# A change to a kernel

A Trainium2 kernel in raw Bass for eight cores. Each change is traced through the code before it is run; then its result is given, and at the end why.

## The inputs

The reference program's inputs, by name, type and shape, before any split over the cores:

~~~text
L0_attn_x: float32 [4, 4096, 1024]
L0_attn_w_down_q: float32 [512, 1024]
L0_attn_w_down_kv: float32 [512, 1024]
L0_attn_w_up_q: float32 [1024, 512]
L0_attn_w_up_k: float32 [1024, 512]
L0_attn_w_up_v: float32 [1024, 512]
L0_attn_w_out: float32 [1024, 1024]
L0_attn_ln_scale: float32 [1024]
L0_attn_ln_bias: float32 [1024]
L0_ffn_attention_mask: float32 [4, 1, 4096, 4096]
L0_ffn_position_ids: int32 [4, 4096]
L0_ffn_router_w: float32 [1024, 1]
L0_ffn_router_b: float32 [1]
L0_ffn_wq: float32 [1024, 1024]
L0_ffn_wk: float32 [1024, 1024]
L0_ffn_wv: float32 [1024, 1024]
L0_ffn_wo: float32 [1024, 1024]
L0_ffn_w1: float32 [1024, 4096]
L0_ffn_w2: float32 [4096, 1024]
L0_ffn_ln1: float32 [1024]
L0_ffn_ln2: float32 [1024]
~~~

## The kernel

This version passes the check below. Parts that the changes do not touch are left out, as marked.

~~~python
import numpy as np
import ml_dtypes
import concourse.bass as bass
import concourse.mybir as mybir
from concourse.bass_core_rust import IndirectOffsetOnAxis
F32 = mybir.dt.float32
BF16 = mybir.dt.bfloat16
I32 = mybir.dt.int32
AF = mybir.ActivationFunctionType
ALU = mybir.AluOpType
AXX = mybir.AxisListType.X
C0G = 0.7978845608028654
# ... lines 13 to 15 left out
S, SQ, D, C, F = 4096, 2048, 1024, 512, 4096
NP = 8
NT = S // 128
NQT = SQ // 128
NBLK = S // 512
NQB = SQ // 512
DC, CC = D // 128, C // 128
KSEL, KC = 512, 511
NKC = S // 128
NU = NP * NQB
NS = NU * NKC
# ... lines 27 to 32 stand in the diff
    t = np.arange(S, dtype=np.float64)[perm]
# ... lines 34 to 60 left out
CONST_SPECS = [
# ... lines 62 to 70 left out
        self.last = None
    def up(self, sem):
        self.n[sem.name] = self.n.get(sem.name, 0) + 1
        self.k += 1
        self.last = (sem, self.n[sem.name])
        return sem, 1
class Side:
    def __init__(self, head, ffn, proj, outp):
        self.head = head
        self.ffn, self.proj, self.outp = ffn, proj, outp
        self.pair, self.due, self.done = 0, [], -1
# ... lines 82 to 96 stand in the diff
                if end:
# ... lines 98 to 104 left out
    def units(self):
        while self.due:
            u = self.due.pop(0)
            if u == NU - NQB:
                for _ in self.ffn:
                    yield
                self.ffn_open = False
            if u >= NU - NQB:
                yield from self.outp(u - (NU - NQB))
            self.done = u
    def run(self):
        for _ in self.head:
            yield
        while True:
            yield from self.units()
            ran = False
            for end in self.ffn:
                ran = True
                if end is None:
                    yield from self.fill()
                    continue
                yield
                if end:
                    break
            else:
                self.ffn_open = False
# ... lines 131 to 137 stand in the diff
                        if end:
                            break
                    else:
                        self.open.discard(p)
            if not ran:
                yield
# ... lines 144 to 169 stand in the diff
    "a_bh a_bt a_c a_ex a_fex a_fl a_h a_ht a_own a_r a_r1 a_rm a_sin a_th a_un a_zt dA0 dA1 dA2 dA3 dBS dBX "
# ... lines 171 to 177 stand in the diff
    def ein(name, shape, dt=F32):
# ... lines 179 to 184 left out
    wdq_t = ein("wdq_t", [D, C]); wdkv_t = ein("wdkv_t", [D, C])
    wuq_t = ein("wuq_t", [C, D]); wuk_t = ein("wuk_t", [C, D]); wuv_t = ein("wuv_t", [C, D])
    wo_t = ein("wo_t", [D, D])
    g2_in = ein("g2", [128, DC]); b2_in = ein("b2", [128, DC])
    rw_in = ein("rw", [D]); rb_in = ein("rb", [1])
# ... lines 190 to 192 left out
    cst = {nm: ein(nm, sh, dt) for nm, sh, dt in CONST_SPECS}
# ... lines 194 to 204 left out
    ckv = sb("ckv", [128, CC, S], BF16)
    cq = sb("cq", [128, CC, SQ], BF16)
# ... lines 207 to 212 left out
    r_q = sb("r_q", [128, 512], BF16)
    r_s = sb("r_s", [128, 512], BF16)
# ... lines 215 to 221 left out
    rln, r12, nmr, w_pm = (den[:, NT * k:NT * k + NT] for k in range(4))
# ... lines 223 to 229 left out
    idbf = sb("idbf", [128, 128], BF16)
# ... lines 231 to 233 left out
    before = sb("before", [32, 32], BF16)
    small = sb("small", [128, 7], F32)
    g2c = sb("g2c", [128, DC], F32)
    b2c = sb("b2c", [128, DC], F32)
    b2bf = sb("b2bf", [128, DC], BF16)
    vb = sb("vb", [128, 2 * CC], F32)
    rbc = sb("rbc", [128, 1], F32)
    mv = sb("mv", [128, NT, 2], F32)
# ... lines 242 to 252 left out
    stc = sb("stc", [128, 4, 8], F32)
    rm = sb("rm", [128, 4, 3], F32)
    FKB = 66
    FA = sb("FA", [128, FKB * 512], BF16)
    def fb(kb, n):
        return FA[:, int(kb * 512):int(kb * 512) + n]
    def ff(kb, n):
        return FA[:, int(kb * 512):int(kb * 512) + 2 * n].bitcast(F32)
    def fi(kb, n):
        return FA[:, int(kb * 512):int(kb * 512) + 2 * n].bitcast(I32)
    xb = [ff(kb, D) for kb in (0, 4, 8, 12, 56, 60)]
    hb_ = [fb(16 + 2 * j, D) for j in range(2)]
    ht = [fb(20 + 8 * j, DC * 512).rearrange("p (c t) -> p c t", c=DC) for j in range(2)]
    wdkv = fb(36, DC * C).rearrange("p (c o) -> p c o", c=DC)
    wdq = fb(44, DC * C).rearrange("p (c o) -> p c o", c=DC)
    rwb = ff(52, D)
    skv = pt.rearrange("p r q -> p (r q)").bitcast(F32).rearrange("p (c o) -> p c o", c=DC)
    sq = kt.rearrange("p a t -> p (a t)").bitcast(F32).rearrange("p (c o) -> p c o", c=DC)
    ukv, uq = (cq[:, 2 * k:2 * k + 2, :].rearrange("p a t -> p (a t)").rearrange("p (c o) -> p c o", c=DC) for k in range(2))
# ... lines 272 to 287 left out
    fcos, fsin = ff(24, 512), ff(26, 512)
# ... lines 289 to 293 left out
    hn = fb(60, D)
    th, tw, tz = ff(62, 512), ff(64, 512), fi(60, 512)
    tzf = ff(60, 512)
    fq = [fb(36 + 2 * j, 512) for j in range(2)]
    fk = [fb(37 + 2 * j, 512) for j in range(2)]
# ... lines 299 to 304 stand in the diff
    x1t = fb(28, DC * 512).rearrange("p (c t) -> p c t", c=DC)
    h1g = fb(36, 8 * 512).rearrange("p (c t) -> p c t", c=8)
    w1s = [fb(44 + 2 * j, DC * 128).rearrange("p (c f) -> p c f", c=DC) for j in range(4)]
# ... lines 308 to 317 left out
    e10, e5, e11 = small[:, 3:4], small[:, 4:5], small[:, 5:6]
    pcol1, invb, sgnb = small[:, 0:1], small[:, 1:2], small[:, 2:3]
    PS = nc.alloc_psum_tensor("PS", [128, 2048], F32).ap()
    PA = nc.alloc_psum_tensor("PA", [128, 512], F32).ap()
    PB = nc.alloc_psum_tensor("PB", [128, 512], F32).ap()
    PG = nc.alloc_psum_tensor("PG", [128, 1024], F32).ap()
    gb = [PG[:, 0:512], PG[:, 512:1024]]
    tpb = [PS[:, 0:512].bitcast(BF16), PS[:, 512:1024].bitcast(BF16)]
    cb = [PS[:, 1024:1536], PS[:, 1536:2048], PA, PB]
# ... lines 327 to 330 left out
    def unit(u):
        return u // NQB, u % NQB
    sem = {n: nc.alloc_semaphore(n) for n in SEMS}
# ... lines 334 to 339 stand in the diff
        def bank(key=None):
            k = t.k
            if k >= 2:
                e.wait_ge(sem["v_turn"], k - 1)
# ... lines 344 to 380 left out
                e.wait_ge(sem["dUB"], 48)
# ... lines 382 to 389 left out
        def outp(qb):
            e.wait_ge(sem["dWO"], 16)
            e.wait_ge(sem[f"dOT{qb % 2}"], 16 * (qb // 2 + 1))
            e.wait_ge(sem["v_ot"], NU - NQB + qb + 1)
            for c in range(4):
                for hb in range(2):
                    b = bank(("op", qb, c, hb))
                    for pr in range(NP):
                        src = ot[qb % 2][:, pr, c * 128:(c + 1) * 128] if pr < NP - 1 else o_buf(NU - NQB + qb)[:, c * 128:(c + 1) * 128]
# ... lines 399 to 403 left out
        def ffn():
# ... lines 405 to 447 left out
                e.wait_ge(sem["v_oh"], it + 1)
# ... lines 449 to 458 left out
            e.wait_ge(sem["v_dig"], 1)
# ... lines 460 to 470 left out
                e.wait_ge(sem["v_hn"], c + 1)
# ... lines 472 to 484 left out
                    e.wait_ge(sem["v_turn"], TURN[("hn", c)])
# ... lines 486 to 508 left out
            for fp in range(NP):
                for kc in range(4):
# ... lines 511 to 517 stand in the diff
                        yield True
                    yield None
                if fp + 1 < NP:
# ... lines 521 to 535 left out
                for kc in range(4):
# ... lines 537 to 539 left out
                    if kc == 1:
# ... lines 541 to 547 stand in the diff
                    b = bank(("fo", qn, c))
                    if c == 0:
                        e.wait_ge(sem[f"dWS{qn % 2}"], 160 + 16 * (qn // 2 + 1))
                        e.wait_ge(sem["v_fo"], NP)
                    for pr in range(NP):
                        m = e.matmul(b[:, 0:256], fo[:, pr, c * 128:(c + 1) * 128], wsl[qn % 2].rearrange("p (c o) -> p c o", c=DC)[:, pr, :],
                                     start=(pr == 0), stop=(pr == NP - 1))
                        if pr == 3:
# ... lines 556 to 562 stand in the diff
                    yield None
                b = bank(("x1t", c))
                e.wait_ge(sem["v_hn"], 4 + c + 1)
# ... lines 566 to 578 left out
                        e.wait_ge(sem["v_turn"], TURN[("x1t", 3)])
# ... lines 580 to 594 left out
                                e.wait_ge(sem["v_g"], 8 * g + (7 if f == 0 else 8))
# ... lines 596 to 600 left out
            for _ in range(FINAL_STEPS):
                yield None
        def head():
# ... lines 604 to 651 stand in the diff
                elif j == 1 and b2 < NQB:
                    for _ in q_turn(0, b2):
# ... lines 654 to 658 left out
        e.wait_ge(sem["a_ht"], NT)
        e.wait_ge(sem["a_c"], c_turns(NBLK - 1))
# ... lines 661 to 684 left out
        u, kc = divmod(i, NKC)
# ... lines 686 to 697 left out
    def tensor_av(e, q, cross):
        u, kc = divmod(4 * q, NKC)
# ... lines 700 to 709 left out
                e.wait_ge(sem["v_turn"], TURN[("v", p, kc // 4)])
        for k in range(kc, kc + 4):
            for low in range(2):
                h = low ^ cross
                r = slice(64 * low, 64 * low + 64)
                m = e.matmul(PB if h else PA, vt[r, p % 2, k, 64 * h:64 * h + 128], pt[r, k % RING, h * 512:(h + 1) * 512],
                             start=(k + cross == 0), stop=(k == NKC - 1 and cross == 1), skip_group_check=True)
        m.then_inc(sem["p_av" if cross else "p_al"], 1)
    def vector_prog(e):
# ... lines 719 to 725 stand in the diff
            return gb[t.k % 2]
        def own():
            e.wait_ge(*c.last)
        def rope(cos, sin, dst):
            b = turn()
            if not ropes[0]:
# ... lines 732 to 739 stand in the diff
            e.tensor_tensor(dst, r_q, cos, ALU.mult).then_inc(*c.up(sem["v_own"]))
            own()
            e.tensor_tensor(r_s, r_s, sin, ALU.mult).then_inc(*c.up(sem["v_own"]))
            own()
            e.tensor_tensor(dst, dst, r_s, ALU.add).then_inc(sem["v_rope"], 1)
            ropes[0] += 1
# ... lines 746 to 764 stand in the diff
            yield True
        def q_turn(p, tb):
# ... lines 767 to 775 left out
            e.tensor_copy(to[:, :, 0:3:2, :], b).then_inc(*t.up(sem["v_turn"]))
# ... lines 777 to 784 left out
        def head():
            for b2 in range(HEAD, NBLK):
                yield from k_turn(0, b2)
                yield from v_turn(0, b2)
        def quotient(u, k):
            if k == 0:
# ... lines 791 to 807 stand in the diff
                    e.wait_ge(sem["dBS"], 32 * BASES)
                if u >= NU - NQB + 2:
# ... lines 810 to 815 stand in the diff
                e.wait_ge(sem["a_bh"], j + 1)
                e.wait_ge(sem["a_bt"], j + 1)
                e.scalar_tensor_tensor(bs, bs, 1.0, den, ALU.add, ALU.mult).then_inc(sem["v_bs"], 1)
            elif k == 1:
                e.wait_ge(sem["v_bs"], 2 * j + 1)
                e.tensor_tensor(den, den, bs, ALU.mult).then_inc(sem["v_bs"], 1)
            elif k == 2:
                e.wait_ge(sem["v_bs"], 2 * j + 2)
                e.scalar_tensor_tensor(bx, den, 2.0, bx, ALU.mult, ALU.add).then_inc(sem["v_b"], 1)
# ... lines 825 to 836 left out
                    e.tensor_tensor(sg[:, h], b, sg[:, h], ALU.mult).then_inc(*t.up(sem["v_turn"]))
                    e.wait_ge(sem["v_turn"], t.k)
                    e.tensor_tensor(a[:, h], sg[:, h], a[:, h], ALU.add).then_inc(sem["v_y"], 1)
                    yield
        def ffn():
            lo, hi, st, thr, cnt, tmp, pas, nd = (tk[:, k:k + 1] for k in range(8))
            e.wait_ge(sem["v_wa"], 1)
            e.wait_ge(sem["p_c"], c_turns(NBLK - 1))
            e.wait_ge(sem["dCL"], 16 * NLATE)
            e.tensor_copy(tokf, tok).then_inc(*c.up(sem["v_own"]))
            e.tensor_reduce(tmp, w_all, AXX, ALU.max, apply_absolute_value=True).then_inc(*c.up(sem["v_own"]))
# ... lines 848 to 851 left out
            e.tensor_reduce(tmp, b[:, 0:128], AXX, ALU.max).then_inc(*t.up(sem["v_turn"]))
            e.wait_ge(sem["v_turn"], t.k)
            e.tensor_scalar(hi, tmp, 1.01, 1e-30, ALU.mult, ALU.add).then_inc(*c.up(sem["v_own"]))
            own()
            e.tensor_scalar(lo, hi, -1.0, None, ALU.mult).then_inc(*c.up(sem["v_own"]))
            yield True
            for r in range(ROUNDS):
                own()
                e.tensor_tensor(st, hi, lo, ALU.subtract).then_inc(*c.up(sem["v_own"]))
                own()
                e.tensor_scalar(st, st, 1.0 / (THR + 1), None, ALU.mult).then_inc(*c.up(sem["v_own"]))
                own()
                e.tensor_scalar(thrs, iota[:, 1:THR + 1], st, lo, ALU.mult, ALU.add).then_inc(*c.up(sem["v_own"]))
                own()
# ... lines 866 to 876 stand in the diff
                e.wait_ge(sem["v_turn"], t.k)
                e.tensor_scalar(tmp, pas, 1.0, None, ALU.add).then_inc(*c.up(sem["v_own"]))
                e.tensor_scalar(thr, pas, THR - 0.5, 1.0e30, ALU.is_ge, ALU.mult).then_inc(*c.up(sem["v_own"]))
                own()
                e.tensor_scalar(tmp, tmp, st, lo, ALU.mult, ALU.add).then_inc(*c.up(sem["v_own"]))
                own()
                e.tensor_tensor(tmp, tmp, thr, ALU.max).then_inc(*c.up(sem["v_own"]))
                own()
                e.tensor_tensor(hi, hi, tmp, ALU.min).then_inc(*c.up(sem["v_own"]))
                e.tensor_scalar(lo, pas, st, lo, ALU.mult, ALU.add).then_inc(*c.up(sem["v_own"]))
                yield True
            own()
            e.tensor_scalar(mhi, w_all, hi, None, ALU.is_ge).then_inc(*c.up(sem["v_own"]))
            e.tensor_scalar(mtmp, w_all, lo, None, ALU.is_ge).then_inc(*c.up(sem["v_own"]))
# ... lines 891 to 895 left out
            e.tensor_copy(crep, b[0:32, 0:128]).then_inc(*c.up(sem["v_own"]))
            e.tensor_reduce(tmp, b[:, 256:288], AXX, ALU.add).then_inc(*t.up(sem["v_turn"]))
            e.wait_ge(sem["v_turn"], t.k)
# ... lines 899 to 905 left out
            e.tensor_scalar(mtmp, b[:, 0:32], nd, None, ALU.is_le).then_inc(*t.up(sem["v_turn"]))
            e.wait_ge(sem["v_turn"], t.k)
            e.tensor_tensor(mtmp, mtmp, mtie, ALU.mult).then_inc(*c.up(sem["v_own"]))
# ... lines 909 to 916 left out
            e.tensor_copy(crep, b[0:32, 0:128]).then_inc(*t.up(sem["v_turn"]))
            e.wait_ge(sem["v_turn"], t.k)
# ... lines 919 to 923 left out
            e.scalar_tensor_tensor(rank, b[:, 0:32], 1.0 + KSEL, tokf, ALU.subtract, ALU.subtract).then_inc(*t.up(sem["v_turn"]))
            e.wait_ge(sem["v_turn"], t.k)
            e.tensor_tensor(rank, rank, msel, ALU.mult).then_inc(*c.up(sem["v_own"]))
            own()
            e.scalar_tensor_tensor(ridx, rank, float(KSEL), tokf, ALU.add, ALU.add).then_inc(*c.up(sem["v_own"]))
# ... lines 929 to 933 left out
                e.tensor_scalar(oh[it % 4], iota, ridx[:, it:it + 1], None, ALU.is_equal).then_inc(sem["v_oh"], 1)
# ... lines 935 to 945 left out
                              b[0:2, :].rearrange("d (g k i) -> d g k i", g=4, k=4)[:, :, k, :]).then_inc(*c.up(sem["v_own"]))
            own()
            e.tensor_copy(digits[0:2, :], b[0:2, :]).then_inc(*t.up(sem["v_turn"]))
            e.wait_ge(sem["v_turn"], t.k)
            e.tensor_scalar(padc, kpad[:, 0:1], -2.0 * S, 2.0 * S, ALU.mult, ALU.add).then_inc(sem["v_dig"], 1)
# ... lines 951 to 954 left out
            e.tensor_copy(self_, b[:, 0:8]).then_inc(*t.up(sem["v_turn"]))
            e.wait_ge(sem["v_turn"], t.k)
            e.wait_ge(sem["v_dig"], 1)
            e.tensor_scalar(self_[:, 3:8:4], self_[:, 3:8:4], padc, None, ALU.add).then_inc(*c.up(sem["v_own"]))
            own()
            e.tensor_copy(selc, self_).then_inc(sem["v_idx"], 1)
# ... lines 961 to 970 left out
                e.scalar_tensor_tensor(x, x, stc[:, k, 1:2], ln1b, ALU.subtract, ALU.mult).then_inc(*c.up(sem["v_own"]))
# ... lines 972 to 974 left out
                e.tensor_scalar(hn, x, stc[:, k, 3:4], None, ALU.mult).then_inc(sem["v_hn"], 1)
# ... lines 976 to 979 left out
                e.tensor_copy(hnt[:, :, k * 128:(k + 1) * 128], b.bitcast(BF16).rearrange("p (c t) -> p c t", c=DC)).then_inc(*t.up(sem["v_turn"]))
# ... lines 981 to 985 left out
            e.tensor_scalar(th, th, invb, None, ALU.mult).then_inc(*c.up(sem["v_own"]))
# ... lines 987 to 990 left out
                e.tensor_scalar(tw, th, 1.0 / TWO_PI, 0.5 + shift / TWO_PI, ALU.mult, ALU.add).then_inc(*c.up(sem["v_own"]))
                own()
                e.tensor_copy(tz, tw).then_inc(*c.up(sem["v_own"]))
                own()
                e.tensor_copy(tw, tz).then_inc(*c.up(sem["v_own"]))
                own()
                e.scalar_tensor_tensor(tw, tw, -TWO_PI, th, ALU.mult, ALU.add).then_inc(*c.up(sem["v_own"]))
                own()
                e.tensor_scalar(tw, tw, shift, None, ALU.add).then_inc(*c.up(sem["v_own"]))
# ... lines 1000 to 1040 left out
            for fp in range(NP):
# ... lines 1042 to 1059 left out
                yield False
# ... lines 1061 to 1067 stand in the diff
                b = turn()
                e.wait_ge(sem["a_fex"], 4 * fp + 4)
                e.reciprocal(ms[1][:, 0:512], b).then_inc(*t.up(sem["v_turn"]))
# ... lines 1071 to 1087 stand in the diff
            e.wait_ge(sem["v_turn"], t.k)
            for k in range(4):
# ... lines 1090 to 1098 stand in the diff
                    e.wait_ge(sem["a_rm"], 1)
                    e.wait_ge(sem["dL2"], 16)
                if k:
                    e.wait_ge(sem["p_turn"], TURN[("x1t", k - 1)])
                e.scalar_tensor_tensor(hn, x1[:, k, :], rm[:, k, 2:3], ln2b, ALU.mult, ALU.mult).then_inc(sem["v_hn"], 1)
# ... lines 1104 to 1113 left out
            for g in range(4):
# ... lines 1115 to 1135 left out
                for hb in range(2):
                    for k in range(4):
# ... lines 1138 to 1145 left out
                        o = x1[:, k, hb * 512:(hb + 1) * 512]
# ... lines 1147 to 1155 stand in the diff
                if k:
# ... lines 1157 to 1162 stand in the diff
            e.wait_ge(sem["v_pr"], 4)
            for _ in range(3):
                yield None
            for k in range(4):
                e.wait_ge(sem["a_zt"], k + 1)
# ... lines 1168 to 1176 stand in the diff
                    e.wait_ge(sem["v_z"], k + 1)
                yield None
        def mask_rows():
# ... lines 1180 to 1189 left out
            e.transpose(m2[part % 3][:, :, k, :], m1[n2 % 2][:, 512 * bh:512 * bh + 512].rearrange("p (b i) -> p b i", b=16)).then_inc(sem["v_mt"], 1)
# ... lines 1191 to 1208 stand in the diff
                if it >= 2:
# ... lines 1210 to 1213 left out
                e.bn_aggr(mv[:, it, :], bn[:, it % 2, :]).then_inc(sem["v_mv"], 1)
# ... lines 1215 to 1220 left out
            if it == NT:
# ... lines 1222 to 1230 left out
                e.wait_ge(sem["a_h"], NT)
# ... lines 1232 to 1234 left out
                e.tensor_copy(statt[:, :, 0], w_all).then_inc(*c.up(sem["v_own"]))
# ... lines 1236 to 1242 stand in the diff
                        pass
                elif j == 1 and b2 < NQB:
                    for _ in q_turn(0, b2):
                        pass
                elif j == 2:
                    for _ in v_turn(0, b2):
                        pass
# ... lines 1250 to 1262 stand in the diff
        c = Count()
# ... lines 1264 to 1284 left out
        def ffn():
# ... lines 1286 to 1315 left out
            for fp in range(NP):
# ... lines 1317 to 1328 left out
                else:
                    for _ in range(6):
# ... lines 1331 to 1342 stand in the diff
                    e.activation(rm[:, :, 2], rm[:, :, 2], AF.Exp, scale=-0.5).then_inc(sem["a_rm"], 1)
# ... lines 1344 to 1360 left out
                    yield from rest(3)
# ... lines 1362 to 1413 stand in the diff
                e.activation(rln, mv[:, :, 1], AF.Ln, bias=e5).then_inc(*c.up(sem["a_own"]))
                e.wait_ge(*c.last)
                e.activation(r1, rln, AF.Exp, scale=-0.5).then_inc(sem["a_r1"], 1)
                e.wait_ge(sem["a_r1"], 1)
                e.activation(rln, mv[:, :, 1], AF.Ln, bias=e11, scale=1.0 + 1e-6).then_inc(*c.up(sem["a_own"]))
# ... lines 1419 to 1458 left out
    def sync_prog(e):
        for it in range(NT):
            if it >= 6:
# ... lines 1462 to 1470 stand in the diff
                    e.dma_start(out=dst, in_=src).then_inc(sem["dCL"], 16)
        sync_base_in(e, 0)
        e.wait_ge(sem["p_c"], c_turns(NBLK - 1))
# ... lines 1474 to 1480 stand in the diff
                        e.wait_ge(sem["dBS"], 32 * (j + 1))
# ... lines 1482 to 1485 left out
            for part in range(8):
                if i == AT[("mt", part)]:
                    e.wait_ge(sem["v_mt"], 2 * (4 * (part // 2) + 3) + part % 2 + 1)
                    for g in range(4):
                        e.dma_start(out=mt_scr[part * 512:(part + 1) * 512, 128 * g:128 * g + 128].rearrange("(b i) q -> i b q", i=32),
                                    in_=m2[part % 3][32 * g:32 * g + 32].rearrange("i b k j -> i b (k j)")).then_inc(sem[f"dMT{part % 3}"], 16)
# ... lines 1492 to 1502 stand in the diff
        e.wait_ge(sem["dO1"], 16 * (NU - NQB) // 2)
# ... lines 1504 to 1533 left out
    def gpsimd_prog(e):
        c = Count()
        def own():
            e.wait_ge(*c.last)
        def gather(out, src, k, done, top=S):
            e.indirect_dma_start(out, None, src, IndirectOffsetOnAxis(selc[:, k:k + 1], 0), bounds_check=top - 1, oob_is_err=False).then_inc(sem[done], 16)
        e.memset(vt[:, :, :, 64:128], 1.0).then_inc(sem["g_vt"], 1)
# ... lines 1541 to 1551 stand in the diff
        for dst, src in ((wuk_b, wuk_t), (wuq_b, wuq_t), (wuv_b, wuv_t)):
            e.dma_start(out=dst, in_=src).then_inc(sem["dPC"], 16)
        e.wait_ge(sem["v_idx"], 1)
        e.memset(stc[:, 3, :], 0.0).then_inc(*c.up(sem["g_own"]))
# ... lines 1556 to 1698 left out
~~~

## The check

Each version is built for the chip and then run in the instruction-level simulator with its race detector on. The run must end, and the outputs must be finite and agree with the reference within bounds. A version can fail by a data race, a semaphore race, a deadlock, NaN or inf, wrong values, a read of memory that it has not written, or a refusal by the build. The simulator fills memory that was never written with NaN and refuses most reads of bytes that still belong to an earlier tile. The race detector takes semaphore waits and drains, with what follows from them, as order. Queue order serves between TensorE's matmuls and transposes, except in the row-tile case below; on another engine it does not order a compute instruction's write after an earlier compute instruction's read, whatever the distance. It also counts as data races, when nothing orders them, two engines on one PSUM bank and 32-partition quadrant, reads included; two matmuls from different row tiles of one tiling mode into one bank and quadrant; and two Pool instructions in which different Q7 cores both read or both write the same 16 partitions, the cores being counted from each operand's start partition. A wait on an engine's compute instruction covers its earlier compute instructions. Most reads of SBUF or PSUM bytes last written under another tensor's name are refused, padding included.

## Change 1, to the kernel above

~~~diff
--- before.py
+++ after.py
@@ -27,6 +27,7 @@
 HEAD = NBLK - 2
 RING = 8
 QUADS = NKC // 4
+PROJ_PACE = 5
 BIG = float(2 * S)
 SHUF = [i ^ 1 for i in range(32)]
 def host_constants(perm):
@@ -82,15 +83,18 @@
         self.left = {p: proj(p) for p in range(1, NP)}
         self.open = set(range(1, NP))
         self.ffn_open, self.spare = True, 0
-        self.now = 0
+        self.now, self.turns = 0, 0
         self.steps = self.run()
+    def may(self):
+        return self.turns * PROJ_PACE <= self.now % (NQB * NKC)
     def fill(self):
         if self.spare:
             self.spare -= 1
             return
         yield from self.units()
         p, n = self.pair + 1, 0
-        if p in self.open:
+        if p in self.open and self.may():
+            self.turns += 1
             for end in self.left[p]:
                 n += 1
                 yield
@@ -131,7 +135,8 @@
             for _ in range(1):
                 yield from self.units()
                 p = self.pair + 1
-                if p in self.open:
+                if p in self.open and self.may():
+                    self.turns += 1
                     for end in self.left[p]:
                         ran = True
                         yield
@@ -144,26 +149,31 @@
     def step(self, i):
         self.now = i
         u, kc = divmod(i, NKC)
-        if kc == 12 and u > 0:
+        if kc == (20 if u == NU - NQB + 1 else 12) and u > 0:
             self.due.append(u - 1)
         next(self.steps)
         if i % (NQB * NKC) == NQB * NKC - 1:
             while self.pair + 1 in self.open:
                 next(self.steps)
             self.pair += 1
+            self.turns = 0
     def finish(self):
         self.due.append(NU - 1)
         while self.done < NU - 1:
             next(self.steps)
-GATHER_STEPS = 12
+GATHER_STEPS = 16
 MASK_STEPS = 24
 POS_STEPS = 4
-FINAL_STEPS = 17
-BASE_AT = (12, 24)
+FINAL_STEPS = 29
+BASE_AT = (15, 26)
+BASE_OUT = (22, 31)
+QUOT_AT = (5, 6, 8, 9, 11, 12)
+X1_STEPS = 14
+RMS_STEPS = 12
 BASES = 2 * NQT
 THR = 32
 ROUNDS = 7
-ROUND_STEPS = 5
+ROUND_STEPS = 8
 NCONST = 4
 NLATE = 8
 SEMS = (
@@ -171,7 +181,7 @@
     "dC dL1 dL2 dMA0 dMA1 dMK dMT0 dMT1 dMT2 dO0 dO1 dOT0 dOT1 dPB dPC dPS dPW dRB dRW dSG0 dSG1 dST dSTW dTB dUA "
     "dUB dUK0 dUK1 dW10 dW11 dW12 dW13 dW20 dW21 dWD dWQ dCL dWO dWS0 dWS1 dX0 dX1 dX2 dX3 dX4 "
     "dX5 dXB dXS0 dXS1 dY0 dY1 dY2 dY3 dZS dZX0 dZX1 dZX2 dZX3 g_nb g_own g_vt p_al p_av p_c p_oh p_sc p_tp p_turn "
-    "p_vb v_b v_b2 v_bs v_dig v_fo v_g v_gw v_hn v_idx v_mt v_mv v_nh v_oh v_ot v_own v_pr "
+    "p_vb v_b v_b2 v_bs v_dig v_fo v_fr v_g v_gw v_hn v_idx v_mt v_mv v_nh v_oh v_ot v_own v_pr "
     "v_rm v_rope v_sc v_st v_tab v_tk v_turn v_u v_vb v_w v_wa v_y v_z ").split()
 def build_program():
     nc = bass.Bass("TRN2", target_bir_lowering=False, dynamic_dma_scratch_size=8192)
@@ -299,6 +309,7 @@
     fp_ = fb(40, 4 * 1024).rearrange("p (k q) -> p k q", k=4)
     ms = [ff(48, 1024), ff(60, 1024)]
     fot = ff(64, 512)
+    rtmp = ff(58, 512)
     fo = fb(52, NP * 512).rearrange("p (c t) -> p c t", c=NP)
     x1 = ff(0, 4 * D).rearrange("p (k o) -> p k o", k=4)
     ln2b = ff(24, D)
@@ -334,6 +345,10 @@
     TURN, ROPE, AT = {}, {}, {}
     def c_turns(b):
         return 0 if b < 0 else 4 * (b + 1) + 4 * min(b + 1, NQB)
+    def downs(b, j):
+        if b == 0:
+            return ([(0, 0), (0, 1), (0, 2), (0, 3)], [], [(1, 0), (1, 1)], [(1, 2), (1, 3)])[j]
+        return [(0, j), (1, j)] if b < NQB else [(0, j)]
     def tensor_prog(e):
         t = Count()
         ropes = [0]
@@ -511,7 +526,7 @@
                     for h in range(2):
                         b = bank()
                         if kc + h == 0:
-                            e.wait_ge(sem["v_turn"], TURN[("f", fp)])
+                            e.wait_ge(sem["v_fr"], 2 * fp + 2)
                         e.matmul(b, fk[fp % 2][64 * h:64 * h + 64, kc * 128:(kc + 1) * 128], fq[fp % 2][64 * h:64 * h + 64, :],
                                  start=True, stop=True).then_inc(*t.up(sem["p_turn"]))
                         TURN[("sc", fp, kc)] = t.k
@@ -541,7 +556,7 @@
                         yield False
                 m.then_inc(*t.up(sem["p_turn"]))
                 yield True
-            for _ in range(6):
+            for _ in range(X1_STEPS):
                 yield None
             for qn in range(4):
                 for c in range(4):
@@ -556,7 +571,7 @@
                             yield False
                     m.then_inc(*t.up(sem["p_turn"]))
                     yield True
-            for _ in range(8):
+            for _ in range(RMS_STEPS):
                 yield None
             for c in range(4):
                 for _ in range(2):
@@ -604,48 +619,52 @@
             for b2 in range(HEAD, NBLK):
                 yield from k_turn(0, b2)
                 yield from v_turn(0, b2)
+        def transposes(it):
+            e.wait_ge(sem["a_h"], it + 1)
+            if it >= 2:
+                e.wait_ge(sem["a_ht"], it - 1)
+            if it == 0:
+                e.wait_ge(sem["dC"], 16 * NCONST)
+            for dc in range(DC):
+                m = e.transpose(tpb[it % 2][:, dc * 128:(dc + 1) * 128], hb_[it % 2][:, dc * 128:(dc + 1) * 128], idbf)
+            m.then_inc(sem["p_tp"], 1)
+        def bias_products(row):
+            e.wait_ge(sem["a_un"], row + 1)
+            e.wait_ge(sem["v_b2"], 1)
+            for cs in range(CC):
+                for dc in range(DC):
+                    m = e.matmul(gb[1][:, 4 * row + cs:4 * row + cs + 1], (ukv, uq)[row][:, dc, cs * 128:(cs + 1) * 128], b2bf[:, dc:dc + 1],
+                                 start=(dc == 0), stop=(dc == DC - 1))
+            m.then_inc(sem["p_vb"], 1)
         nc_ = 0
         for it in range(NT + 4):
             tb, j = divmod(it, 4)
-            if it < NT:
-                e.wait_ge(sem["a_h"], it + 1)
-                if it >= 2:
-                    e.wait_ge(sem["a_ht"], it - 1)
-                if it == 0:
-                    e.wait_ge(sem["dC"], 16 * NCONST)
-                for dc in range(DC):
-                    m = e.transpose(tpb[it % 2][:, dc * 128:(dc + 1) * 128], hb_[it % 2][:, dc * 128:(dc + 1) * 128], idbf)
-                m.then_inc(sem["p_tp"], 1)
-            if it == 3:
-                e.wait_ge(sem["a_un"], 2)
-                e.wait_ge(sem["v_b2"], 1)
-                for row, w in ((0, ukv), (1, uq)):
-                    for cs in range(CC):
-                        for dc in range(DC):
-                            m = e.matmul(cb[3][:, 4 * row + cs:4 * row + cs + 1], w[:, dc, cs * 128:(cs + 1) * 128], b2bf[:, dc:dc + 1],
-                                         start=(dc == 0), stop=(dc == DC - 1))
-                m.then_inc(sem["p_vb"], 1)
+            if it == 8:
+                bias_products(1)
+            if it < NT and tb != 1:
+                transposes(it)
             b1 = tb - 1
             if 0 <= b1 < NBLK:
                 e.wait_ge(sem["a_ht"], 4 * (b1 + 1))
-                for w, on in ((wdkv, True), (wdq, b1 < NQB)):
-                    if not on:
-                        continue
-                    if nc_ < 2:
-                        e.wait_ge(sem["v_gw"], nc_ + 1)
-                    if nc_ == 3:
-                        e.wait_ge(sem["v_vb"], 1)
+                for row, o in downs(b1, j):
+                    if nc_ in (0, 4):
+                        e.wait_ge(sem["v_gw"], 1 + nc_ // 4)
                     if nc_ >= 4:
                         e.wait_ge(sem["a_c"], nc_ - 3)
                     for dc in range(DC):
-                        m = e.matmul(cb[nc_ % 4], w[:, dc, j * 128:(j + 1) * 128], ht[b1 % 2][:, dc, :], start=(dc == 0), stop=(dc == DC - 1))
+                        m = e.matmul(cb[nc_ % 4], (wdkv, wdq)[row][:, dc, o * 128:(o + 1) * 128], ht[b1 % 2][:, dc, :], start=(dc == 0), stop=(dc == DC - 1))
                     m.then_inc(sem["p_c"], 1)
                     nc_ += 1
+            if it == 5:
+                bias_products(0)
+            if tb == 1:
+                transposes(it)
             b2 = tb - 2
             if 0 <= b2 < HEAD:
                 e.wait_ge(sem["a_c"], c_turns(b2))
                 if b2 + j == 0:
                     e.wait_ge(sem["dUA"], 48)
+                    e.wait_ge(sem["v_vb"], 2)
                 if j == 0:
                     for _ in k_turn(0, b2):
                         pass
@@ -719,7 +738,7 @@
         c = Count()
         t = Count()
         ropes = [0]
-        frope = []
+        frope = [0]
         masks = [0]
         def turn():
             e.wait_ge(sem["p_turn"], t.k + 1)
@@ -732,8 +751,8 @@
                 e.wait_ge(sem["dTB"], 32)
             if ropes[0]:
                 e.wait_ge(sem["v_rope"], ropes[0])
-            if frope:
-                e.wait_ge(sem["v_turn"], frope[-1])
+            if frope[0]:
+                e.wait_ge(sem["v_fr"], frope[0])
             e.tensor_copy(r_q, b).then_inc(*t.up(sem["v_turn"]))
             e.wait_ge(sem["v_turn"], t.k)
             e.stream_shuffle(r_s.bitcast(I32), r_q.bitcast(I32), SHUF).then_inc(*c.up(sem["v_own"]))
@@ -746,19 +765,19 @@
         def ffn_rope(dst, fp):
             b = turn()
             e.wait_ge(sem["v_rope"], ropes[0])
-            if frope:
-                e.wait_ge(sem["v_turn"], frope[-1])
+            if frope[0]:
+                e.wait_ge(sem["v_fr"], frope[0])
             if fp >= 2:
                 e.wait_ge(sem["v_fo"], fp - 1)
-            e.tensor_copy(r_q, b).then_inc(*c.up(sem["v_own"]))
-            own()
+            e.tensor_copy(r_q, b).then_inc(*t.up(sem["v_turn"]))
+            e.wait_ge(sem["v_turn"], t.k)
             e.stream_shuffle(r_s.bitcast(I32), r_q.bitcast(I32), SHUF).then_inc(*c.up(sem["v_own"]))
             e.tensor_tensor(fot, r_q, fcos, ALU.mult).then_inc(*c.up(sem["v_own"]))
             own()
-            e.tensor_tensor(b, r_s, fsin, ALU.mult).then_inc(*c.up(sem["v_own"]))
+            e.tensor_tensor(rtmp, r_s, fsin, ALU.mult).then_inc(*c.up(sem["v_own"]))
             own()
-            e.tensor_tensor(dst, fot, b, ALU.add).then_inc(*t.up(sem["v_turn"]))
-            frope.append(t.k)
+            e.tensor_tensor(dst, fot, rtmp, ALU.add).then_inc(sem["v_fr"], 1)
+            frope[0] += 1
         def k_turn(p, tb):
             yield False
             rope(ctab[:, tb * 512:(tb + 1) * 512], stab[:, tb * 512:(tb + 1) * 512], kt[:, p % 2, tb * 512:(tb + 1) * 512])
@@ -791,17 +810,19 @@
                 e.wait_ge(sem["a_fl"], u + 1)
                 e.wait_ge(sem["v_b"], min(BASES, 2 * u + 2))
                 e.transpose(den[64:128, :], osa[64:128, :]).then_inc(*c.up(sem["v_own"]))
+            elif k == 1:
                 e.transpose(den[0:64, :], osb[0:64, :]).then_inc(*c.up(sem["v_own"]))
-            elif k == 1:
+            elif k == 2:
                 own()
                 e.reciprocal(dinv[64:128, :], den[64:128, 0:512:32]).then_inc(*c.up(sem["v_own"]))
                 e.reciprocal(dinv[0:64, :], den[0:64, 0:512:32]).then_inc(*c.up(sem["v_own"]))
                 own()
                 e.tensor_copy(dswp[0:64, :], dinv[64:128, :]).then_inc(*c.up(sem["v_own"]))
                 e.tensor_copy(dswp[64:128, :], dinv[0:64, :]).then_inc(*c.up(sem["v_own"]))
+            elif k == 3:
                 own()
                 e.transpose(den.rearrange("p (b j) -> p b j", j=32), dswp.unsqueeze(2).broadcast_to([128, 16, 32])).then_inc(*c.up(sem["v_own"]))
-            elif k == 2:
+            elif k == 4:
                 if 1 <= u <= NU - NQB:
                     e.wait_ge(sem[f"dO{(u - 1) % 2}"], 16 * ((u - 1) // 2 + 1))
                 if u == NU - NQB + 1:
@@ -810,6 +831,7 @@
                     e.wait_ge(sem["p_turn"], TURN[("op", u - (NU - NQB) - 2, 3, 1)])
                 own()
                 e.tensor_tensor(o_buf(u)[0:64, :], osa[0:64, :], den[0:64, :], ALU.mult).then_inc(*c.up(sem["v_own"]))
+            elif k == 5:
                 e.tensor_tensor(o_buf(u)[64:128, :], osb[64:128, :], den[64:128, :], ALU.mult).then_inc(sem["v_ot"], 1)
         def base(j, k):
             if k == 0:
@@ -866,11 +888,12 @@
                 e.tensor_tensor(pas32, w_all.unsqueeze(1).broadcast_to([128, THR, NT]),
                                 thrs.unsqueeze(2).broadcast_to([128, THR, NT]), ALU.is_ge).then_inc(*c.up(sem["v_own"]))
                 yield None
+                yield None
                 own()
                 e.tensor_reduce(flags, pas32, AXX, ALU.add).then_inc(*c.up(sem["v_own"]))
                 own()
                 e.tensor_copy(cntb, flags).then_inc(sem["v_tk"], 1)
-                for _ in range(ROUND_STEPS - 1):
+                for _ in range(ROUND_STEPS - 2):
                     yield None
                 b = turn()
                 e.tensor_scalar(flags, b[:, 0:THR], float(KSEL), 0.0, ALU.is_ge, ALU.add, accum_out=pas).then_inc(*t.up(sem["v_turn"]))
@@ -1061,7 +1084,7 @@
                 b = turn()
                 if fp:
                     e.wait_ge(sem["v_fo"], fp)
-                e.wait_ge(sem["v_turn"], frope[-1])
+                e.wait_ge(sem["v_fr"], frope[0])
                 e.tensor_copy(fot, b).then_inc(*t.up(sem["v_turn"]))
                 yield True
                 yield False
@@ -1071,17 +1094,18 @@
                 e.wait_ge(sem["v_turn"], t.k)
                 e.tensor_tensor(fo[:, fp, :], fot, ms[1][:, 0:512], ALU.mult).then_inc(sem["v_fo"], 1)
                 yield True
-            for _ in range(6):
-                yield None
+            for n in range(X1_STEPS):
+                kk = n - (X1_STEPS - 6)
+                if kk == 0:
+                    e.wait_ge(sem["dXB"], 16 * 4)
+                if 0 <= kk < 4:
+                    e.tensor_scalar(x1[:, kk, :], x1[:, kk, :], stc[:, kk, 1:2], stc[:, kk, 2:3], ALU.subtract, ALU.mult).then_inc(*c.up(sem["v_own"]))
+                yield None
+            own()
             for n in range(16):
                 qn, k = n // 4, n % 4
                 yield False
                 b = turn()
-                if n == 0:
-                    e.wait_ge(sem["dXB"], 16 * 4)
-                    for kk in range(4):
-                        e.tensor_scalar(x1[:, kk, :], x1[:, kk, :], stc[:, kk, 1:2], stc[:, kk, 2:3], ALU.subtract, ALU.mult).then_inc(*c.up(sem["v_own"]))
-                    own()
                 o = x1[:, k, qn * 256:(qn + 1) * 256]
                 e.tensor_tensor(o, o, b[:, 0:256], ALU.add).then_inc(*t.up(sem["v_turn"]))
                 yield True
@@ -1090,9 +1114,10 @@
                 if k:
                     own()
                 e.scalar_tensor_tensor(hn, x1[:, k, :], 1.0, x1[:, k, :], ALU.mult, ALU.mult, accum_out=rm[:, k, 0:1]).then_inc(*c.up(sem["v_own"]))
+                yield None
             own()
             e.tensor_scalar(rm[:, :, 1], rm[:, :, 0], 1.0 / D, 1e-6, ALU.mult, ALU.add).then_inc(sem["v_rm"], 1)
-            for _ in range(8):
+            for _ in range(RMS_STEPS - 4):
                 yield None
             for k in range(4):
                 if k == 0:
@@ -1147,9 +1172,9 @@
                         e.scalar_tensor_tensor(o, b, 0.5, o, ALU.mult, ALU.add).then_inc(*t.up(sem["v_turn"]))
                         yield True
             e.wait_ge(sem["v_turn"], t.k)
-            for k in range(4):
-                e.tensor_scalar(x1[:, k, :], x1[:, k, :], stc[:, k, 0:1], None, ALU.mult).then_inc(*c.up(sem["v_own"]))
-            for _ in range(6):
+            for k in range(6):
+                if k < 4:
+                    e.tensor_scalar(x1[:, k, :], x1[:, k, :], stc[:, k, 0:1], None, ALU.mult).then_inc(*c.up(sem["v_own"]))
                 yield None
             for k in range(4):
                 e.wait_ge(sem[f"dZX{k}"], 16)
@@ -1157,6 +1182,7 @@
                     e.wait_ge(sem["v_pr"], k)
                 own()
                 e.tensor_scalar(zt, zx[k], stc[:, k, 1:2], stc[:, k, 2:3], ALU.subtract, ALU.mult).then_inc(*c.up(sem["v_own"]))
+                yield None
                 own()
                 e.scalar_tensor_tensor(x1[:, k, :], zt, stc[:, k, 4:5], x1[:, k, :], ALU.mult, ALU.add).then_inc(sem["v_pr"], 1)
                 yield None
@@ -1168,9 +1194,11 @@
                 e.scalar_tensor_tensor(zs[k], zs[k], 1.0, x1[:, k, :], ALU.add, ALU.mult).then_inc(*c.up(sem["v_own"]))
                 own()
                 e.tensor_scalar(zt, zx[k], stc[:, k, 1:2], stc[:, k, 2:3], ALU.subtract, ALU.mult).then_inc(*c.up(sem["v_own"]))
+                yield None
                 e.tensor_scalar(zs[k], zs[k], 0.5, None, ALU.mult).then_inc(*c.up(sem["v_own"]))
                 own()
                 e.tensor_tensor(zt, zt, zs[k], ALU.mult).then_inc(*c.up(sem["v_own"]))
+                yield None
                 own()
                 e.tensor_tensor(zx[k], zx[k], zt, ALU.add).then_inc(sem["v_z"], 1)
                 if k < 3:
@@ -1191,18 +1219,16 @@
             masks[0] += 1
             if k == 3:
                 AT[("mt", part)] = side.now
-        e.wait_ge(sem["dC"], 16 * NCONST)
-        e.tensor_copy(b2bf, b2c).then_inc(sem["v_b2"], 1)
         for it in range(NT + 4):
-            if it in (2, 3):
-                e.wait_ge(sem["dWD" if it == 2 else "dWQ"], 16)
-                st, w = ((skv, wdkv), (sq, wdq))[it - 2]
+            if it == 3:
+                e.wait_ge(sem["dC"], 16 * NCONST)
+                e.tensor_copy(b2bf, b2c).then_inc(sem["v_b2"], 1)
+            if it in (4, 7):
+                e.wait_ge(sem["dWD" if it == 4 else "dWQ"], 16)
+                st, w = ((skv, wdkv), (sq, wdq))[it // 5]
                 for dc in range(DC):
                     m = e.tensor_scalar(w[:, dc, :], st[:, dc, :], g2c[:, dc:dc + 1], None, ALU.mult)
                 m.then_inc(sem["v_gw"], 1)
-            if it == 5:
-                e.wait_ge(sem["p_vb"], 1)
-                e.tensor_copy(vb, cb[3][:, 0:2 * CC]).then_inc(sem["v_vb"], 1)
             if it < NT:
                 x = xb[it % 6]
                 e.wait_ge(sem[f"dX{it % 6}"], 16 * (it // 6 + 1))
@@ -1236,7 +1262,11 @@
                 e.tensor_copy(statt[:, :, 1], mv[:, :, 0]).then_inc(*c.up(sem["v_own"]))
                 e.tensor_copy(statt[:, :, 2], r1).then_inc(*c.up(sem["v_own"]))
                 e.tensor_copy(statt[:, :, 3], r13).then_inc(*c.up(sem["v_own"]))
-            b2, j = divmod(it - 10, 4)
+            if it in (6, 9):
+                row = it // 9
+                e.wait_ge(sem["p_vb"], row + 1)
+                e.tensor_copy(vb[:, 4 * row:4 * row + 4], gb[1][:, 4 * row:4 * row + 4]).then_inc(sem["v_vb"], 1)
+            b2, j = divmod(it - 11, 4)
             if 0 <= b2 < HEAD:
                 if j == 0:
                     for _ in k_turn(0, b2):
@@ -1250,13 +1280,13 @@
         side = Side(head(), ffn(), proj, outp)
         for i in range(NS):
             u, kc = divmod(i, NKC)
-            if u and 4 <= kc < 7:
-                quotient(u - 1, kc - 4)
+            if u and kc in QUOT_AT:
+                quotient(u - 1, QUOT_AT.index(kc))
             for h in range(2):
-                if 2 * u + h < BASES and 1 <= kc - BASE_AT[h] <= 3:
-                    base(2 * u + h, kc - BASE_AT[h] - 1)
+                if 2 * u + h < BASES and kc - BASE_AT[h] in (1, 3, 5):
+                    base(2 * u + h, (kc - BASE_AT[h]) // 2)
             side.step(i)
-        for k in range(3):
+        for k in range(len(QUOT_AT)):
             quotient(NU - 1, k)
         side.finish()
     def scalar_prog(e):
@@ -1331,12 +1361,12 @@
                         yield None
                 yield from rest(2)
                 yield from rest(2)
-            for _ in range(6):
+            for _ in range(X1_STEPS):
                 yield None
             for _ in range(16):
                 yield from rest(2)
-            for n in range(8):
-                if n == 2:
+            for n in range(RMS_STEPS):
+                if n == 6:
                     e.wait_ge(sem["v_rm"], 1)
                     e.activation(rm[:, :, 2], rm[:, :, 1], AF.Ln).then_inc(*c.up(sem["a_own"]))
                     e.wait_ge(*c.last)
@@ -1362,52 +1392,62 @@
             for _ in range(6):
                 yield None
             for k in range(4):
+                yield None
                 e.wait_ge(sem["v_pr"], k + 1)
                 e.activation(zs[k], x1[:, k, :], AF.Tanh, scale=0.5).then_inc(sem["a_zt"], 1)
                 yield None
-            for _ in range(7):
-                yield None
-        for dst, src in ((small, cst["c_small"]), (g2c, g2_in), (b2c, b2_in), (idbf, cst["c_idbf"])):
+            for _ in range(15):
+                yield None
+        e.dma_start(out=rwb, in_=rw_in.partition_broadcast(128)).then_inc(sem["dRW"], 16)
+        for dst, src in ((small, cst["c_small"]), (idbf, cst["c_idbf"]), (g2c, g2_in), (b2c, b2_in)):
             e.dma_start(out=dst, in_=src).then_inc(sem["dC"], 16)
-        e.dma_start(out=rwb, in_=rw_in.partition_broadcast(128)).then_inc(sem["dRW"], 16)
         e.dma_start(out=rbc, in_=rb_in.partition_broadcast(128)).then_inc(sem["dRB"], 16)
         e.wait_ge(sem["dC"], 16 * NCONST)
+        def rstd(it):
+            e.wait_ge(sem["v_mv"], it + 1)
+            e.activation(rln[:, it:it + 1], mv[:, it, 1:2], AF.Ln, bias=e10, scale=1.0 + 1e-5).then_inc(*c.up(sem["a_own"]))
+            e.wait_ge(*c.last)
+            e.activation(r12[:, it:it + 1], rln[:, it:it + 1], AF.Exp, scale=-0.5).then_inc(sem["a_r"], 1)
+        def normed(k):
+            e.wait_ge(sem["g_nb"], k + 1)
+            if k >= 2:
+                e.wait_ge(sem["p_tp"], k - 1)
+            e.activation(hb_[k % 2], xb[k % 6], AF.Identity, bias=nmr[:, k:k + 1], scale=r12[:, k:k + 1]).then_inc(sem["a_h"], 1)
+        def turned(k):
+            tb, jj = divmod(k, 4)
+            e.wait_ge(sem["p_tp"], k + 1)
+            if jj == 0 and tb >= 2:
+                e.wait_ge(sem["p_c"], c_turns(tb - 2))
+            e.activation(ht[tb % 2][:, :, jj * 128:(jj + 1) * 128], tpb[k % 2].rearrange("p (c t) -> p c t", c=DC), AF.Copy).then_inc(sem["a_ht"], 1)
+        down_at = {6 + 4 * b + j: downs(b, j) for b in range(NBLK) for j in range(4)}
+        down_at[6], down_at[7] = downs(0, 0)[0:2], downs(0, 0)[2:4]
         nc_ = 0
         for it in range(NT + 6):
-            if it < NT:
-                e.wait_ge(sem["v_mv"], it + 1)
-                e.activation(rln[:, it:it + 1], mv[:, it, 1:2], AF.Ln, bias=e10, scale=1.0 + 1e-5).then_inc(*c.up(sem["a_own"]))
-                e.wait_ge(*c.last)
-                e.activation(r12[:, it:it + 1], rln[:, it:it + 1], AF.Exp, scale=-0.5).then_inc(sem["a_r"], 1)
-            if it in (2, 3):
-                e.wait_ge(sem["dWD" if it == 2 else "dWQ"], 16)
-                st, w = ((skv, ukv), (sq, uq))[it - 2]
-                e.activation(w, st, AF.Copy).then_inc(sem["a_un"], 1)
-            if it == 4:
+            if it <= 3:
+                rstd(it)
+            if 1 <= it <= NT:
+                normed(it - 1)
+            if 1 <= it <= 4:
+                turned(it - 1)
+            if 4 <= it < NT:
+                rstd(it)
+            if 6 <= it <= NT + 1:
+                turned(it - 2)
+            b1 = (it - 6) // 4
+            if it == 7:
                 for dst, src in ((ctab, cst["c_ctab"]), (stab, cst["c_stab"])):
                     e.dma_start(out=dst, in_=src).then_inc(sem["dTB"], 16)
-            if 1 <= it <= NT:
-                k = it - 1
-                e.wait_ge(sem["g_nb"], k + 1)
-                if k >= 2:
-                    e.wait_ge(sem["p_tp"], k - 1)
-                e.activation(hb_[k % 2], xb[k % 6], AF.Identity, bias=nmr[:, k:k + 1], scale=r12[:, k:k + 1]).then_inc(sem["a_h"], 1)
-            if 2 <= it <= NT + 1:
-                k = it - 2
-                tb, jj = divmod(k, 4)
-                e.wait_ge(sem["p_tp"], k + 1)
-                if jj == 0 and tb >= 2:
-                    e.wait_ge(sem["p_c"], c_turns(tb - 2))
-                e.activation(ht[tb % 2][:, :, jj * 128:(jj + 1) * 128], tpb[k % 2].rearrange("p (c t) -> p c t", c=DC), AF.Copy).then_inc(sem["a_ht"], 1)
-            b1, j = divmod(it - 6, 4)
-            if 0 <= b1 < NBLK:
-                if nc_ == 0:
-                    e.wait_ge(sem["v_vb"], 1)
-                for dst, col, on in ((ckv, j, True), (cq, CC + j, b1 < NQB)):
-                    if on:
-                        e.wait_ge(sem["p_c"], nc_ + 1)
-                        e.activation(dst[:, j, b1 * 512:(b1 + 1) * 512], cb[nc_ % 4], AF.Identity, bias=vb[:, col:col + 1]).then_inc(sem["a_c"], 1)
-                        nc_ += 1
+            for row, o in down_at.get(it, ()):
+                if nc_ in (0, 4):
+                    e.wait_ge(sem["v_vb"], 1 + nc_ // 4)
+                e.wait_ge(sem["p_c"], nc_ + 1)
+                e.activation((ckv, cq)[row][:, o, b1 * 512:(b1 + 1) * 512], cb[nc_ % 4], AF.Identity,
+                             bias=vb[:, CC * row + o:CC * row + o + 1]).then_inc(sem["a_c"], 1)
+                nc_ += 1
+            if it in (4, 7):
+                e.wait_ge(sem["dWD" if it == 4 else "dWQ"], 16)
+                st, w = ((skv, ukv), (sq, uq))[it // 5]
+                e.activation(w, st, AF.Copy).then_inc(sem["a_un"], 1)
             if it == NT:
                 e.wait_ge(sem["v_mv"], NT)
                 e.wait_ge(sem["a_r"], NT)
@@ -1462,9 +1502,9 @@
                 e.wait_ge(sem["v_w"], it - 5)
                 e.wait_ge(sem["a_h"], it - 5)
             e.dma_start(out=xb[it % 6], in_=x_in[it * 128:(it + 1) * 128, :]).then_inc(sem[f"dX{it % 6}"], 16)
-            if it in (1, 3):
-                st, w = ((skv, wdkv_t), (sq, wdq_t))[it // 2]
-                e.dma_start(out=st, in_=w.rearrange("(c p) o -> p c o", p=128)).then_inc(sem["dWQ" if it == 3 else "dWD"], 16)
+            if it in (3, 5):
+                st, w = ((skv, wdkv_t), (sq, wdq_t))[it // 4]
+                e.dma_start(out=st, in_=w.rearrange("(c p) o -> p c o", p=128)).then_inc(sem["dWQ" if it == 5 else "dWD"], 16)
             if it == 12:
                 for dst, src in ((upper, cst["c_upper"]), (ones, cst["c_ones"]), (kpad, cst["c_kpad"]), (before, cst["c_before"]),
                                  (tok, cst["c_tok"]), (pos, pos_in), (tokhl, cst["c_tokhl"]), (iota, cst["c_iota"])):
@@ -1474,7 +1514,7 @@
         e.dma_start(out=ln1b, in_=ln1_in.partition_broadcast(128)).then_inc(sem["dL1"], 16)
         for i in range(NS):
             u, kc = divmod(i, NKC)
-            for j, k0 in ((2 * u, BASE_AT[0] + 4), (2 * u + 1, BASE_AT[1] + 4)):
+            for j, k0 in ((2 * u, BASE_OUT[0]), (2 * u + 1, BASE_OUT[1])):
                 if kc == k0 and 0 <= j < BASES:
                     sync_base_out(e, j)
                     if j + 1 < BASES:
@@ -1492,11 +1532,12 @@
             if i == AT["hn"]:
                 e.wait_ge(sem["dST"], 16 * 4)
                 e.dma_start(out=pos_scr.rearrange("(k p) -> p k", p=128), in_=stc[:, :, 5], allow_slow_non_contiguous=True).then_inc(sem["dPS"], 16)
+            if i == AT["hn"] + 8:
                 e.wait_ge(sem["dPS"], 16)
                 e.wait_ge(sem["dSTW"], 16)
                 e.dma_start(out=th, in_=pos_scr.partition_broadcast(128)).then_inc(sem["dPB"], 16)
             if i == AT["f"]:
-                e.wait_ge(sem["v_turn"], TURN[("f", NP - 1)])
+                e.wait_ge(sem["v_fr"], 2 * NP)
                 e.dma_start(out=ln2b, in_=ln2_in.partition_broadcast(128)).then_inc(sem["dL2"], 16)
         e.wait_ge(sem["dZS"], 16 * 8)
         e.wait_ge(sem["dO0"], 16 * (NU - NQB) // 2)
@@ -1541,11 +1582,9 @@
         for it in range(NT):
             e.wait_ge(sem["a_r"], it + 1)
             e.tensor_scalar(nmr[:, it:it + 1], mv[:, it, 0:1], r12[:, it:it + 1], -1.0, ALU.mult, ALU.mult).then_inc(sem["g_nb"], 1)
-            if it not in (3, 16):
+            if it not in (6, 16):
                 continue
-            p, up = (0, sem["dUA"]) if it == 3 else (1, sem["dUB"])
-            if p == 0:
-                e.wait_ge(sem["dWQ"], 16)
+            p, up = (0, sem["dUA"]) if it == 6 else (1, sem["dUB"])
             e.dma_start(out=wk[:, p], in_=wuk_t[:, p * 128:(p + 1) * 128].rearrange("(c p) o -> p c o", p=128)).then_inc(up, 16)
             e.dma_start(out=wq[:, p], in_=wuq_t[:, p * 128:(p + 1) * 128].rearrange("(c p) o -> p c o", p=128)).then_inc(up, 16)
             e.dma_start(out=wv[:, p], in_=wuv_t[:, p * 128:(p + 1) * 128].rearrange("(c p) o -> p c o", p=128)).then_inc(up, 16)
~~~

### Trace

1. Hunks in order.
- Constants and Side: `PROJ_PACE`, `turns`, `may()`; the out-projection due step is 20 for `u == NU - NQB + 1`; longer `*_STEPS`; `BASE_AT`, `BASE_OUT`, `QUOT_AT`.
- Semaphore `v_fr` is new; `rtmp = ff(58, 512)`; `downs(b, j)`.
- PE: waits `v_fr` before FFN scores; X1 and RMS padding; head rebuilt, with bias products in `gb[1]`.
- Vector: `ffn_rope` through `rtmp`; quotient in six parts; rounds, X1, RMS and final spread out; `v_gw` at 4 and 7; `vb` at 6 and 9; turns at `it - 11`.
- Scalar: paddings, head rebuilt. Sync: weight loads at 3 and 5, base out, `pos` split, `v_fr`. Pool: `dUA` loads at 6, without the `dWQ` wait.

2. Pace. Does `while self.pair + 1 in self.open: next(self.steps)` ever spin? There `now % 128 = 127`, so `turns` up to 25 pass. A pair has 8 k, 8 v and 4 q turns, plus one call that exhausts the generator: 21, and the last is allowed at 20·5 = 100. It ends. `turns` and `now` evolve alike on every engine if the yields match, which steps 3 and 4 count.

3. Yield counts.
- Rounds: vector 2 + (8−2) = 8 = `ROUND_STEPS`.
- X1: 14 on PE, vector and scalar.
- RMS: vector 4 + 8 = 12; PE 12; scalar 12.
- Final: vector 6 + 4·2 + 3 + 4·3 = 29; scalar 6 + 4·2 + 15 = 29; `FINAL_STEPS` = 29.

4. Waits inside these stretches. Scalar waits `v_rm` at RMS step 6, and vector raises it at step 4. Scalar waits `v_pr` k+1 at final step 7+2k, where vector issues it; `a_zt` is wanted from step 17. X1 normalises at n = 8..11, and `own()` follows before the adds. Other work may move `c.last` at a yield, but only to a later `v_own` count, which covers the earlier one. `zt` is rewritten after `v_pr` k or `v_z` k. No cycle here.

5. `rtmp` occupies kb 58..60. `fo = fb(52, NP * 512)` is kb 52..60, so `rtmp` is exactly `fo[:, 6:8]`. Does a rope clobber attention output? The PE code tests `if fp + 1 < NP` between the scores and the value products, and vector takes `e.wait_ge(sem["v_fr"], frope[0])` before copying the value turn into `fot`. So rope 7 belongs to pass 6, before `fo[:, 6]` is written. Pass 7 has no rope. Slots 6 and 7 are written after `v_fr` 16, hence after the last `rtmp` read. Both names are views of `FA`.

6. `v_fr` arithmetic: two ropes per pass, 2·fp+2 before scores of fp, 2·NP = 16 before `ln2b` (kb 24..28) overwrites `fcos` and `fsin`. `fot` is guarded by `v_fo` fp−1, `r_q` by `v_fr` and `v_rope`. The PSUM bank is released by the copy, and nothing touches `b` afterwards.

7. Head, first trips. PE 0..3 transposes; scalar it does `normed(it-1)`, `turned(it-1)`. PE 3 needs `a_h` 4 and `a_ht` 2, both available. PE 4: `a_ht` 4 (scalar 4), `v_gw` 1 (vector 4), four kv products, `p_c` = 4. PE 5: `bias_products(0)` needs `a_un` 1 (end of scalar 4) and `v_b2` (vector 3). Vector 6 takes `p_vb` 1, giving `v_vb` 1. Scalar 6 then evacuates nc 0 and 1 (`a_c` 2). PE 6 needs `v_gw` 2 from the start of vector 7, plus `a_c` 1 and 2. Vector reaches 7 because x6 needs only `v_w` 1 and `a_h` 1, and `dWQ` is issued at sync 5 ahead of any sync wait.

8. Middle: PE 7 needs `a_c` 3, 4 from scalar 7, whose `turned(5)` needs `p_tp` 6 from PE 5. Scalar 8 blocks at nc 4 on `v_vb` 2, which comes from vector 9, after `p_vb` 2 from PE 8. Is that a circle? PE 8 needs PE 7's `transposes(7)`, hence `a_h` 8, which scalar 8 issues first through `normed(7)`; `a_un` 2 came at scalar 7. x9 needs `a_h` 4. It unwinds. PE 8 then needs `a_h` 9, `a_ht` 8, `a_c` 5 and 6 from scalar 8 and 9.

9. Order of evacuation: `down_at` 6 and 7 hold the halves of `downs(0,0)`, 8 and 9 the q products: nc 0..7, same as PE. Later blocks use `[(0, j), (1, j)]` on both. Block 0 totals 8 = `c_turns(0)`. `turned` covers 0..3 then 4..31.

10. Memory in the head. Does PE's row 1 write to `gb[1]` collide with vector's row 0 read? PE 6 waited `a_c` 1, which followed `v_vb` 1, so that read is over. The first turns need `v_vb` 2, so `gb[1]` is free. The PSUM page says a first matmul clears bits and not data; each column's group closes before the next opens. `cq` holds `ukv` and `uq`; scalar first writes `cq` at nc 4 after `v_vb` 2, hence after both products, and nc 0..3 go to `ckv`. `sq` lies in `kt`: vector and scalar read it before `v_gw` 2 and `a_un` 2, which PE awaited ahead of the first rope turn.

11. Last head trips: vector turns run to `it` = 33 below 36. PE's `v_turn(0, 5)` is turn 15 and needs 14 finished, the last at vector 29, before vector 32's `a_h` wait. No block.

12. Quotient parts: k = 2, 3, 4 open with `own()`, so `den` is rewritten after its readers. The waits for `o_buf` sit in k = 4, ahead of both writes; `v_ot` ends k = 5 at kc 12, before `side.step`. Base parts at 16, 18, 20 and 27, 29, 31 map to 0, 1, 2; sync sends at 22 and 31. Scalar's guard on `den` is left out, but `v_ot` still covers the last read.

13. Unit 30's quotient, at unit 31 kc 11, waits for the out-projection of query block 0, due at unit 29 kc 20 behind any FFN remainder. That leaves 55 steps for eight turns plus the remainder. How much FFN remains depends on left-out lines.

14. The `pos` split puts the `th` load at `AT["hn"] + 8`. Vector's wait on `dPB` and the point where `AT["hn"]` is set are left out; if that wait came before step +8, sync's intervening waits could matter. Printed lines show no such circle.

15. Weighing: every printed dependency unwinds. The riskiest new access is `rtmp` over `fo[:, 6:8]`, closed by the `v_fr` wait before the `fot` copy. The residual danger is a hang from step placement (13, 14). The forecast is a pass.

Verdict before the run: it passes the check (chance of passing: 76 in 100).

### Result

The version passed the check. It also gave the right result on a Trainium2 chip.

## Why change 1 passed

A near version failed with a data race:

~~~text
RaceCondition: Single-core race (core 0)
READ(FA) without proper synchronization with prior op WRITE(FA) that updates dL2 to 16, but this READ only waited on dL2 >= 0. The prior op is SDMA packets on HWDGE queue of SP (qSPDynamicHW) engines 0,1,2,3,4,5,6,7,8,9,10,11,12,13,14,15 (#166 on engine 0).
Prior Instruction I-20644 :  SP DMACopy out=[dt.float32@FA_set+6144:[[16896, 128], [1, 1024]]] in=[dt.float32@ln2_set:[[0, 128], [1, 1024]]] queue=qSPDynamicHW mode=Copy oob_is_err=True cce_op=AluOpType.bypass single_packet=False ant_dge_precooked=True  update:S[dL2]+=16
[cut]
~~~

From that version to this one:

~~~diff
--- before.py
+++ after.py
@@ -112,5 +112,4 @@
             if u == NU - NQB:
                 for _ in self.ffn:
-                    print('flush',self.now)
                     yield
                 self.ffn_open = False
@@ -133,6 +132,4 @@
                     break
             else:
-                self.ffn_open or print('x',end='')
-                if self.ffn_open: print('ffn end',self.now)
                 self.ffn_open = False
             for _ in range(1):
@@ -153,5 +150,5 @@
         self.now = i
         u, kc = divmod(i, NKC)
-        if kc == 12 and u > 0:
+        if kc == (20 if u == NU - NQB + 1 else 12) and u > 0:
             self.due.append(u - 1)
         next(self.steps)
@@ -1541,5 +1538,5 @@
                 e.dma_start(out=th, in_=pos_scr.partition_broadcast(128)).then_inc(sem["dPB"], 16)
             if i == AT["f"]:
-                e.wait_ge(sem["v_turn"], TURN[("f", NP - 1)])
+                e.wait_ge(sem["v_fr"], 2 * NP)
                 e.dma_start(out=ln2b, in_=ln2_in.partition_broadcast(128)).then_inc(sem["dL2"], 16)
         e.wait_ge(sem["dZS"], 16 * 8)
~~~

The most fragile place is the load of `ln2b` over the rope tables. `ln2b = ff(24, D)` fills kb 24 to 28, exactly where `fcos` (24 to 26) and `fsin` (26 to 28) lie.

Change 1 moves the `v_turn` increment of `ffn_rope` from its last add to its first instruction, the copy into `r_q`. The products with `fcos` and `fsin` come after that copy. `TURN[("f", NP - 1)]` therefore no longer shows that the tables have been read. In the kernel before the change the old wait was sound, because the increment sat on the last add.

This version waits `e.wait_ge(sem["v_fr"], 2 * NP)`. Two ropes for each of eight passes raise `v_fr` to 16, each on its last add after `own()`.

The near version kept the `v_turn` wait. Its message names SP's write at `FA_set+6144`, 1024 fp32 wide. 24·512 bf16 elements are 6144 fp32, so this is `ln2b`, with `dL2`. The reader is cut. The last rope's copy waits for the `v_fr` of the earlier ropes, so of the table reads only the last rope's products with `fcos` and `fsin` are left uncovered by the old count.

The rule comes from the message and the check: semaphore waits or drains, with what follows from them, must order these accesses. The two print hunks are inert. The move from step 12 to step 20 only changes pacing; alone it is not run.

The trace in hindsight. The forecast was right. Step 6 decided it: it counts 2·NP = 16 and puts that before `ln2b` overwrites `fcos` and `fsin`. It did not say that the old `v_turn` wait would now pass too early, and step 15 ranked `rtmp` over `fo[:, 6:8]` as the riskiest access instead.

One sentence of step 9 is false: "Later blocks use `[(0, j), (1, j)]` on both" holds only for blocks 1 to 3. For blocks 4 to 7, `downs` returns `[(0, j)]` alone. The conclusion stands, since PE and scalar both take their order from `downs`.

The counts of 29 final steps, 55 steps of slack and block 0's 8 products on `p_c` recount correctly. Steps 2, 5, 11, 12, 13 and 14 rest partly on left-out lines: the turn lists, the place of the next pass's ropes, the guard on `den`, the remaining FFN work and the `dPB` wait. The pass settles the doubts of 13 and 14 for this schedule: no hang occurred.

To carry over. When an increment moves from the last instruction of a sequence to an earlier one, check every wait on the old count, on other engines and DMA queues too, for the reads and writes that it no longer covers.
